# A change to a kernel

A Trainium2 kernel in raw Bass. Each change is traced through the code before it is run; then its result is given, and at the end why.

## The inputs

From the reference program:

~~~python
kernel_name = 'mk_flamingo_gated_d1_seqx_r2_0bf9e9'
~~~

The reference program's inputs, by name, type and shape:

~~~text
x: float32 [16, 256, 1024]
ctx_512: float32 [16, 256, 256]
g_xattn: float32 [1]
g_ffn: float32 [1]
L0_ffn_w_cls: float32 [64, 1024]
L0_ffn_bias: float32 [64]
L0_ffn_w_gate_up: float32 [32, 1024, 1024]
L0_ffn_w_down: float32 [32, 512, 1024]
~~~

## The kernel

This version passes the check below. Parts that the changes do not touch are left out, as marked.

~~~python
from contextlib import ExitStack
import concourse.bass as bass
from concourse import mybir
F32 = mybir.dt.float32
F16 = mybir.dt.float16
I32 = mybir.dt.int32
U32 = mybir.dt.uint32
ALU = mybir.AluOpType
ACT = mybir.ActivationFunctionType
AXX = mybir.AxisListType.X
P = 128
D = 32
G = 4
KV = 8
NH = G * KV
S = 256
T2 = S // P
H = NH * D
KB = H // P
NROUTED = 32
NALL = 64
TOPK = 8
CAP = 512
CT = CAP // P
FF = 512
FB = FF // P
ROUTE_SCALE = 1.5
LN_EPS = 1e-5
ROUTE_EPS = 1e-20
XS_SCALE = 64.0
C_SCALE = 16.0
W_SCALE = 256.0
A_SCALE = 32.0
M_SCALE = 32768.0
P_LOG = 12
NO_SLOT = float(1 << 20)
TR_P, TR_R = 12, 6
CHUNKS = FB + 2
WRING = 3
class Tally:
    def __init__(self, engine, sem, base=0):
        self.engine, self.sem, self.base, self.n = engine, sem, base, 0
    def add(self, instruction):
        instruction.then_inc(self.sem, 1)
        self.n += 1
        return self.base + self.n
    def wait(self, value=None):
        self.engine.wait_ge(self.sem, self.base + self.n if value is None else value)
    def close(self, steps):
        assert self.n == steps, (self.n, steps)
def gated_block_kernel(nc, x, ctx_512, g_xattn, g_ffn, w_cls, bias, w_gate_up, w_down, out, nb=16, ne=NROUTED):
    ntok = nb * S
    x_v = x.rearrange("b (t p) h -> b p t h", p=P)
    c_v = ctx_512.rearrange("b (t p) h -> b p t h", p=P)
# ... lines 55 to 58 left out
    pairs = nc.dram_tensor("pairs", [ntok, 2 * H], F16).ap()
    lists = nc.dram_tensor("lists", [NROUTED * CAP, 2], I32).ap()
    pairs_v = pairs.rearrange("(b t p) h -> b p t h", p=P, t=T2)
    lists_v = lists.rearrange("(e p c) w -> e p (c w)", p=P, c=CT)
    lists_all = lists.rearrange("(p a) w -> p (a w)", p=P)
    with ExitStack() as whole:
        stack = [whole]
        def sb(name, shape, dt=F32):
            return stack[-1].enter_context(nc.sbuf_tensor(name, shape, dt))
        def sem(name):
            return whole.enter_context(nc.semaphore(name))
        psum = whole.enter_context(nc.psum_tensor("psum", [P, 8, 512], F32))
        ident = sb("ident", [P, P], F16)
        wraw = sb("wraw", [P, WRING, 2048])
        wpair = sb("wpair", [P, WRING, 2, 2048], F16)
        first = ExitStack()
        stack.append(first)
        x1 = sb("x1", [P, T2, H])
        xr = sb("xr", [P, T2, H])
        xn = sb("xn", [P, T2, H])
        cx = sb("cx", [P, T2, KV, D])
        qd = sb("qd", [P, T2, NH, 3, D], F16)
        kd = sb("kd", [P, 2, T2, KV, 98], F16)
# ... lines 82 to 170 left out
        pool_order = sem("pool_order")
# ... lines 172 to 185 left out
        t_full, t_free = sem("t_full"), sem("t_free")
# ... lines 187 to 202 left out
        def fills_p(b):
            return 0 if isinstance(b, int) and b == 0 else (TR_P + TR_R) * (b - 1) + TR_P
        def fills_r(b):
            last = isinstance(b, int) and b == nb - 1
            return (TR_P + TR_R) * b + (TR_P if last else 2 * TR_P)
        def fill_q(b, kv):
            return fills_p(b) + 2 + kv + (1 if kv >= 6 else 0)
        def fill_m(b, hf):
            return fills_p(b) + (11 if hf else 8)
        def loops(eng, step):
            step(0, 0, False)
            with eng.Fori(0, (nb - 2) // 2) as i:
                step(2 * i + 1, 1, False)
                step(2 * i + 2, 0, False)
            step(nb - 1, 1, True)
        def loops2(eng, step):
            step(0, 0, False)
            with eng.Fori(0, (ne - 2) // 2) as i:
                step(2 * i + 1, 1, False)
                step(2 * i + 2, 0, False)
            step(ne - 1, 1, True)
        def is_first(b):
            return isinstance(b, int) and b == 0
        def apart(eng):
            spare = spares.setdefault(eng.engine, None) or eng.alloc_register("spare")
            if spares[eng.engine] is None:
                eng.reg_mov(spare, 0)
            spares[eng.engine] = spare
            eng.reg_add(spare, spare, 0)
        spares = {}
        block = whole.enter_context(nc.Block())
        @block.sync
        def _(sp):
            sp.dma_start(gates[:, 0:1], g_xattn.rearrange("(a b) -> a b", a=1).to_broadcast([P, 1])).then_inc(small_in, 16)
            sp.dma_start(gates[:, 1:2], g_ffn.rearrange("(a b) -> a b", a=1).to_broadcast([P, 1])).then_inc(small_in, 16)
            sp.dma_start(bias_b[:], bias.rearrange("(a b) -> a b", a=1).to_broadcast([P, NALL])).then_inc(small_in, 16)
            sp.dma_start(wcraw, w_cls).then_inc(small_in, 16)
            sp.dma_start(x1[:], x_v[0]).then_inc(x1_in, 16)
            sp.dma_start(cx[:], c_v[0].rearrange("p t (k d) -> p t k d", d=D)).then_inc(cx_in, 16)
            sp.wait_ge(consts, 1)
            sp.dma_start(lists_all, empty[:].rearrange("p a w -> p (a w)")).then_inc(lists_set, 16)
            def load_next(b):
                sp.wait_ge(qd_ready, b)
                sp.wait_ge(kd_ready, b)
                sp.dma_start(x1[:], x_v[b]).then_inc(x1_in, 16)
                sp.dma_start(cx[:], c_v[b].rearrange("p t (k d) -> p t k d", d=D)).then_inc(cx_in, 16)
            def maxima(b, par):
                for hf in range(2):
                    sp.wait_ge(x_free, fill_m(b, hf) + 1)
                    if not is_first(b) and not (isinstance(b, int) and b < 2):
                        sp.wait_ge(t_full, 16 * (b - 1))
                    hs = hf * NH // 2
                    for part in range(2):
                        sp.dma_start(qs[96 + part:97 + part, par, hs:hs + NH // 2, :],
                                     mrow[16 * part:16 * part + 16, hf, :]).then_inc(mrow_in[hf], 16)
            def store(b):
                sp.wait_ge(x2_ready, b + 1)
                sp.dma_start(o_v[b], x2[:]).then_inc(x2_out, 16)
                sp.wait_ge(xs_ready, b + 1)
                sp.dma_start(pairs_v[b], xs[:].rearrange("p t a h -> p t (a h)")).then_inc(pairs_out, 16)
            def step(b, par, last):
                if not is_first(b):
                    store(b - 1)
                    sp.wait_ge(x2_ready, b)
                sp.dma_start(xr[:], x_v[b]).then_inc(xr_in, 16)
                if not last:
                    if not (isinstance(b, int) and b == nb - 2):
                        pass
                    maxima(b + 1, 1 - par)
            load_next_limit = nb
            maxima(0, 0)
            def full_step(b, par, last):
                if not last and not (isinstance(b, int) and b >= load_next_limit - 1):
                    load_next(b + 1)
                step(b, par, last)
            loops(sp, full_step)
            store(nb - 1)
            def weights(e, i):
                r = i % WRING
                n = CHUNKS * e + i
                if not (isinstance(n, int) and n < WRING):
                    sp.wait_ge(wpair_lo, n - WRING + 1)
                if i < FB:
# ... lines 286 to 292 left out
            def get_slots(e, par):
                if not (isinstance(e, int) and e < 2):
                    sp.wait_ge(added, 16 * CT * (e - 1))
                sp.dma_start(slots[:, par].rearrange("p c w -> p (c w)"), lists_v[e]).then_inc(slots_in[par], 16)
            for i in range(WRING):
                weights(0, i)
            sp.wait_ge(lists_out, 16 * T2 * TOPK * nb)
            sp.wait_ge(stage1, 4)
            sp.wait_ge(x2_out, 16 * nb)
            sp.wait_ge(pairs_out, 16 * nb)
            get_slots(0, 0)
            def step2(e, par, last):
                if not last:
                    get_slots(e + 1, 1 - par)
                for i in range(WRING, CHUNKS):
                    weights(e, i)
                if not last:
                    for i in range(WRING):
                        weights(e + 1, i)
            loops2(sp, step2)
            sp.wait_ge(added, 16 * CT * ne)
        @block.gpsimd
        def _(pool):
            def const(ins):
                ins.then_inc(pool_order, 1)
                pool_n[0] += 1
                pool.wait_ge(pool_order, pool_n[0])
            pool_n = [0]
            const(pool.iota(empty[:], pattern=[[0, NROUTED * CT], [0, 2]], base=int(NO_SLOT), channel_multiplier=0))
            pool.memset(ident[:], 0.0).then_inc(consts, 1)
            pool.wait_ge(consts, 1)
            const(pool.affine_select(out=ident[:], in_=ident[:], compare_op=ALU.not_equal, fill=1.0, base=0,
                                     pattern=[[-1, P]], channel_multiplier=1))
            const(pool.memset(ones[:], 1.0))
            const(pool.affine_select(out=tri[:], in_=ones[:], compare_op=ALU.is_gt, fill=0.0, base=0,
                                     pattern=[[1, P]], channel_multiplier=-1))
            const(pool.iota(iota_e[:], pattern=[[1, NROUTED]], base=0, channel_multiplier=0,
                            allow_small_or_imprecise_dtypes=True))
            const(pool.iota(slot0[:], pattern=[[CAP, NROUTED]], base=-int(NO_SLOT), channel_multiplier=0,
                            allow_small_or_imprecise_dtypes=True))
            const(pool.iota(token[:], pattern=[[P, T2], [0, TOPK]], base=0, channel_multiplier=1,
                            allow_small_or_imprecise_dtypes=True))
            const(pool.memset(half[:], -0.5))
            const(pool.memset(pbias[:], P_LOG * 0.6931471805599453))
            const(pool.memset(carry[:], 0.0))
            const(pool.memset(kd[:], 1.0))
            const(pool.memset(ks[96:98, :, :, :], M_SCALE))
            pool.memset(half[:], -0.5).then_inc(consts, 1)
            pool.wait_ge(consts, 2)
            def power(which, n):
                pool.wait_ge(var_ready, n)
                pool.tensor_tensor(rstd[:, which], veps[:, which], half[:], ALU.pow).then_inc(rstd_ready, 1)
            def norm1(b):
                power(0, 1 if is_first(b) else 2 * b)
            def norm2(b, last=False):
                power(1, 2 * b + 3 - (1 if last else 0))
            def low_probs(b, kv):
                u = 16 * b + 2 * kv + 1
                pool.wait_ge(phi_ready, u + 1)
                if not (isinstance(u, int) and u < 4):
                    pool.wait_ge(v_full, 8 * b + kv - 1)
                r = (2 * kv + 1) % 4
                pool.tensor_tensor(plo[:, r], prob[:, 1], phi[:, r], ALU.subtract).then_inc(plo_pool, 1)
            def scatter(b, n0, n1):
                if n0 == 0:
                    pool.wait_ge(entry_ready, b + 1)
                    apart(pool)
                for n in range(n0, n1):
                    pool.indirect_dma_start(
                        out=lists, out_offset=bass.IndirectOffsetOnAxis(ap=dest[:, n:n + 1].bitcast(U32), axis=0),
                        in_=entry[:, n, :], in_offset=None, bounds_check=NROUTED * CAP - 1,
                        oob_is_err=False).then_inc(lists_out, 16)
            def step(b, par, last):
                if not is_first(b):
                    norm2(b - 1)
                if not last:
                    norm1(b + 1)
                for kv in range(KV):
                    low_probs(b, kv)
                    if not is_first(b) and kv >= 4:
                        scatter(b - 1, (kv - 4) * 4, (kv - 3) * 4)
            norm1(0)
            pool.wait_ge(lists_set, 16)
            loops(pool, step)
            norm2(nb - 1, True)
            scatter(nb - 1, 0, T2 * TOPK)
            pool.wait_ge(lists_out, 16 * T2 * TOPK * nb)
            pool.memset(slots[:], 0).then_inc(stage1, 1)
            pool.wait_ge(stage1, 4)
            pool.wait_ge(pairs_out, 16 * nb)
            pool.wait_ge(x2_out, 16 * nb)
            pool.memset(xg[:], 0.0).then_inc(pool_order, 1)
            pool.wait_ge(pool_order, pool_n[0] + 1)
            def gather(e, par):
                pool.wait_ge(slots_in[par], 8 * e + 16 if par == 0 else 8 * (e + 1))
                if not is_first(e):
                    pool.wait_ge(gt_full, 8 * e)
                apart(pool)
                for c in range(CT):
                    pool.indirect_dma_start(
                        out=xg[:, c].rearrange("p a h -> p (a h)"), out_offset=None, in_=pairs,
                        in_offset=bass.IndirectOffsetOnAxis(ap=slots[:, par, c, 0:1].bitcast(U32), axis=0),
                        bounds_check=ntok - 1, oob_is_err=False).then_inc(gathered, 16)
            def add(e, par):
                if not is_first(e):
                    pool.wait_ge(added, 16 * CT * e)
                for c in range(CT):
                    pool.wait_ge(y_free, 8 * e + 5 + c)
                    apart(pool)
                    pool.indirect_dma_start(
                        out=o_rows, out_offset=bass.IndirectOffsetOnAxis(ap=slots[:, par, c, 0:1].bitcast(U32), axis=0),
                        in_=ys[:, c, :], in_offset=None, bounds_check=ntok - 1, oob_is_err=False,
                        compute_op=ALU.add).then_inc(added, 16)
            def step2(e, par, last):
                if not last:
                    gather(e + 1, 1 - par)
                add(e, par)
            gather(0, 0)
            loops2(pool, step2)
            pool.wait_ge(added, 16 * CT * ne)
        @block.scalar
        def _(act):
            act.wait_ge(small_in, 64)
            act.activation(tgate[:], gates[:], ACT.Tanh).then_inc(setup_act, 1)
            act.activation(wcpair[:, 0, :], wcraw, ACT.Copy, scale=W_SCALE).then_inc(setup_act, 1)
            act.wait_ge(consts, 2)
            def hi_q(b):
                act.wait_ge(nmr_ready, 1 if is_first(b) else 2 * b)
                if not is_first(b):
                    act.wait_ge(x_full, fill_q(b - 1, KV - 1) + 1)
                for t in range(T2):
                    for c in range(2):
                        act.activation(qd[:, t, :, c, :], x1[:, t].rearrange("p (h d) -> p h d", d=D), ACT.Identity,
                                       scale=rstd[:, 0, t:t + 1], bias=nmr[:, 0, t:t + 1]).then_inc(qhi_ready, 1)
            def hi_k(b, par):
                act.wait_ge(cx_in, 16 * (b + 1))
                if not (isinstance(b, int) and b < 2):
                    act.wait_ge(v_full, 8 * (b - 1))
                for c in (0, 2):
                    act.activation(kd[:, par, :, :, c * D:(c + 1) * D], cx[:], ACT.Copy, scale=C_SCALE).then_inc(khi_ready, 1)
            def hi_x(b, last=False):
                act.wait_ge(nmr_ready, 2 * b + 3 - (1 if last else 0))
                if not is_first(b):
                    act.wait_ge(x_full, fills_r(b - 1) + 4)
                    act.wait_ge(pairs_out, 16 * b)
                for t in range(T2):
                    act.activation(xs[:, t, 0, :], x2[:, t], ACT.Identity, scale=rstd[:, 1, t:t + 1],
                                   bias=nmr[:, 1, t:t + 1]).then_inc(xhi_ready, 1)
            def k_stack(b, par):
                for u in range(2):
                    act.wait_ge(x_full, fills_p(b) + u + 1)
                    act.activation(ks[0:96, par, 4 * u:4 * u + 4, :].rearrange("p k s -> p (k s)"), ps_x16[0:96, :],
                                   ACT.Copy).then_inc(x_free, 1)
            def q_stack(b, par, kv):
                act.wait_ge(x_full, fill_q(b, kv) + 1)
                if kv == 0 and not (isinstance(b, int) and b < 2):
                    act.wait_ge(t_full, 16 * (b - 1))
                act.activation(qs[0:96, par, G * kv:G * kv + G, :].rearrange("p k s -> p (k s)"), ps_x16[0:96, :],
                               ACT.Copy).then_inc(x_free, 1)
            def m_rows(b, hf):
                act.wait_ge(x_full, fill_m(b, hf) + 1)
                if not is_first(b):
                    act.wait_ge(mrow_in[hf], 32 * b)
                act.activation(mrow[:, hf, :], ps_x16[0:32, 0:S], ACT.Copy).then_inc(x_free, 1)
            def x_stack(b):
                for u in range(4):
                    t, part = u // 2, u % 2
                    act.wait_ge(x_full, fills_r(b) + u + 1)
                    act.activation(xt[:, part, t].rearrange("p k s -> p (k s)"), ps_x16[:, :],
                                   ACT.Copy).then_inc(x_free, 1)
            def router_exp(b):
                act.wait_ge(lneg_ready, b + 1)
                for t in range(T2):
                    act.activation(lexp[:, t], lg[:, t], ACT.Exp, bias=lneg[:, t:t + 1],
                                   scale=1.0 / (XS_SCALE * W_SCALE)).then_inc(lexp_ready, 1)
            def exps(b, kv):
                for tt in range(2):
                    u = 2 * kv + tt
                    n = 16 * b + u
                    act.wait_ge(t_full, n + 1)
                    if not (isinstance(n, int) and n < 2):
                        act.wait_ge(plo_dve if tt == 0 else plo_pool, 8 * b + kv)
                    act.activation(prob[:, tt], ps_t[:, u % 2], ACT.Exp, bias=pbias[:],
                                   scale=1.0 / (XS_SCALE * C_SCALE * float(D) ** 0.5)).then_inc(t_free, 1)
# ... lines 477 to 483 left out
            def step(b, par, last):
                for kv in range(KV):
                    exps(b, kv)
                    if kv == 0 and not is_first(b):
                        hi_x(b - 1)
                    if kv == 1 and not last:
                        hi_q(b + 1)
                        hi_k(b + 1, 1 - par)
                    if kv == 1 and not is_first(b):
                        x_stack(b - 1)
                    if kv == 2 and not is_first(b):
                        router_exp(b - 1)
                    if kv == 4 and not last:
                        k_stack(b + 1, 1 - par)
                    if kv == 7 and not last:
                        m_rows(b + 1, 0)
                    if kv >= 4 and not last:
                        q_stack(b + 1, 1 - par, 2 * kv - 8)
                        q_stack(b + 1, 1 - par, 2 * kv - 7)
                if not last:
                    m_rows(b + 1, 1)
# ... lines 505 to 515 left out
            router_exp(nb - 1)
            act.wait_ge(lexp_ready, 2 * nb)
            act.activation(tgate[:, 0:1], pbias[:], ACT.Copy).then_inc(stage1, 1)
            act.wait_ge(stage1, 4)
            def split_hi(e, i):
                n = CHUNKS * e + i
                r = i % WRING
                act.wait_ge(w_in[r], 32 * (2 * e + i // WRING + 1))
                if i >= WRING:
                    act.wait_ge(gu_full, 2 * (FB * e + i - WRING + 1))
                elif not is_first(e):
                    if i == 0:
                        act.wait_ge(gu_full, 2 * FB * e)
                    else:
                        act.wait_ge(y_full, 8 * e - 8 + 4 * i)
                act.activation(wpair[:, r, 0], wraw[:, r], ACT.Copy, scale=W_SCALE).then_inc(wpair_hi, 1)
            def silu(e, j):
                n = FB * e + j
                act.wait_ge(gu_full, 2 * n + 1)
                if not (isinstance(n, int) and n < 2):
                    act.wait_ge(a32_ready, n - 1)
                act.activation(sg[:, j % 2], ps_gu[:, j % 2, 0], ACT.Silu, scale=1.0 / (XS_SCALE * W_SCALE)).then_inc(sg_ready, 1)
            def act_hi(e, j):
                n = FB * e + j
                act.wait_ge(a32_ready, n + 1)
                if not is_first(e) and j == 0:
                    act.wait_ge(y_full, 8 * e)
                act.activation(apair[:, 0, j], a32[:, j % 2], ACT.Copy).then_inc(ahi_ready, 1)
            def y_out(e, par, m):
                n, c = m // CT, m % CT
                act.wait_ge(y_full, 8 * e + m + 1)
                if not is_first(e) and n == 0 and c == 0:
                    act.wait_ge(added, 16 * CT * e)
                act.activation(ys[:, c, n * 512:(n + 1) * 512], ps_y[:, m % 2], ACT.Copy,
                               scale=slots[:, par, c, 1:2].bitcast(F32)).then_inc(y_free, 1)
            def step2(e, par, last):
                act.wait_ge(slots_in[par], 8 * e + 16 if par == 0 else 8 * (e + 1))
                for j in range(FB):
                    if j + 2 < CHUNKS:
                        split_hi(e, j + 2)
                    silu(e, j)
                    act_hi(e, j)
                for m in range(8):
                    if m == 0 and not last:
                        split_hi(e + 1, 0)
                    if m == 4 and not last:
                        split_hi(e + 1, 1)
                    y_out(e, par, m)
# ... lines 564 to 567 left out
        def _(dve):
            setup = Tally(dve, dve_order)
            def link(ins, tally):
                tally.add(ins)
                tally.wait()
            dve.wait_ge(setup_act, 2)
            dve.tensor_scalar(tg_at[:], tgate[:, 0:1], 1.0 / C_SCALE, None, ALU.mult).then_inc(setup_dve, 1)
            dve.tensor_scalar(tg_ff[:], tgate[:, 1:2], ROUTE_SCALE / (A_SCALE * W_SCALE), None, ALU.mult).then_inc(setup_dve, 1)
            dve.scalar_tensor_tensor(out=wcpair[:, 1, :], in0=wcraw, scalar=W_SCALE, in1=wcpair[:, 0, :],
                                     op0=ALU.mult, op1=ALU.subtract).then_inc(setup_dve, 1)
            for u in range(2):
                dve.wait_ge(wc_t, u + 1)
                dve.tensor_copy(wc[:, :, u, :], ps_x16[:, 0:KB * NALL].rearrange("p (k e) -> p k e", k=KB)).then_inc(setup_dve, 1)
            dve.wait_ge(consts, 2)
            dve.wait_ge(setup_dve, 5)
            def norm_stats(src, which, tally):
                for t in range(T2):
                    for c in range(2):
                        tally.add(dve.bn_stats(stats[:, which, t, c], src[:, t, 512 * c:512 * c + 512]))
                tally.wait()
                apart(dve)
                for t in range(T2):
                    tally.add(dve.bn_aggr(mv[:, which, t], stats[:, which, t]))
                tally.wait()
                scale = XS_SCALE ** -2
                dve.tensor_scalar(veps[:, which], mv[:, which, :, 1], scale, LN_EPS * scale, ALU.mult, ALU.add).then_inc(var_ready, 1)
            def norm_apply(src, which, n, tally):
                dve.wait_ge(rstd_ready, n)
                dve.scalar_tensor_tensor(out=nmr[:, which], in0=mv[:, which, :, 0], scalar=-1.0, in1=rstd[:, which],
                                         op0=ALU.mult, op1=ALU.mult).then_inc(nmr_ready, 1)
                dve.wait_ge(nmr_ready, n)
                for t in range(T2):
                    tally.add(dve.tensor_scalar(xn[:, t], src[:, t], rstd[:, which, t:t + 1], nmr[:, which, t:t + 1],
                                                ALU.mult, ALU.add))
                tally.wait()
            def stats_q(b, tally):
                dve.wait_ge(x1_in, 16 * (b + 1))
                norm_stats(x1, 0, tally)
            def low_q(b, tally):
                norm_apply(x1, 0, 1 if is_first(b) else 2 * b, tally)
                if not is_first(b):
                    dve.wait_ge(x_full, fill_q(b - 1, KV - 1) + 1)
                for t in range(T2):
                    dve.wait_ge(qhi_ready, 4 * b + 2 * t + 2)
                    ins = dve.tensor_tensor(qd[:, t, :, 2, :], xn[:, t].rearrange("p (h d) -> p h d", d=D),
                                            qd[:, t, :, 0, :], ALU.subtract)
                    if t == 0:
                        tally.add(ins)
                ins.then_inc(qd_ready, 1)
            def low_k(b, par):
                dve.wait_ge(khi_ready, 2 * b + 2)
                dve.scalar_tensor_tensor(out=kd[:, par, :, :, D:2 * D].rearrange("p t k d -> p (t k) d"),
                                         in0=cx[:].rearrange("p t k d -> p (t k) d"), scalar=C_SCALE,
                                         in1=kd[:, par, :, :, 0:D].rearrange("p t k d -> p (t k) d"),
                                         op0=ALU.mult, op1=ALU.subtract).then_inc(kd_ready, 1)
            def maxima(b, kv):
                for t in range(T2):
                    for pr in range(2):
                        n = 32 * b + 4 * kv + 2 * t + pr
                        dve.wait_ge(s_full, n + 1)
                        if kv == 0 and t == 0 and pr == 0 and not is_first(b):
                            dve.wait_ge(mpair_ready, 2 * b)
                        h = G * kv + 2 * pr
                        dve.tensor_reduce(mx[:, t, h:h + 2], ps_s[:, pr].rearrange("p (h s) -> p h s", h=2),
                                          AXX, ALU.max).then_inc(s_free, 1)
            def max_pairs(b, hf, tally):
                dve.wait_ge(s_free, 32 * b + 16 * (hf + 1))
                if not is_first(b):
                    dve.wait_ge(x_full, fill_m(b - 1, hf) + 1)
                src = mx[:, :, hf * 16:hf * 16 + 16]
                link(dve.tensor_scalar(mpair[:, hf, :, 0, :], src, -1.0 / M_SCALE, None, ALU.mult), tally)
                dve.scalar_tensor_tensor(out=mpair[:, hf, :, 1, :], in0=src, scalar=-1.0 / M_SCALE,
                                         in1=mpair[:, hf, :, 0, :], op0=ALU.mult, op1=ALU.subtract).then_inc(mpair_ready, 1)
            def low_probs(b, kv):
                u = 16 * b + 2 * kv
                dve.wait_ge(phi_ready, u + 1)
                if not (isinstance(u, int) and u < 4):
                    dve.wait_ge(v_full, 8 * b + kv - 1)
                r = (2 * kv) % 4
                dve.tensor_tensor(plo[:, r], prob[:, 0], phi[:, r], ALU.subtract).then_inc(plo_dve, 1)
            def heads_out(b, kv, tally):
                dve.wait_ge(v_full, 8 * b + kv + 1)
                link(dve.reciprocal(recip[:], ps_v[:, :, :, D]), tally)
                dve.tensor_tensor(at[:, :, G * kv:G * kv + G, :], ps_v[:, :, :, 0:D],
                                  recip[:].unsqueeze(3).to_broadcast([P, T2, G, D]), ALU.mult).then_inc(v_free, 1)
            def residual(b, tally, last=False):
                dve.wait_ge(xr_in, 16 * (b + 1))
                dve.wait_ge(v_free, 8 * (b + 1))
                if not is_first(b):
                    dve.wait_ge(x2_out, 16 * b)
                    dve.wait_ge(xs_ready, b)
                dve.scalar_tensor_tensor(out=x2[:].rearrange("p t h -> p (t h)"), in0=at[:].rearrange("p t h d -> p (t h d)"),
                                         scalar=tg_at[:], in1=xr[:].rearrange("p t h -> p (t h)"),
                                         op0=ALU.mult, op1=ALU.add).then_inc(x2_ready, 1)
                dve.wait_ge(x2_ready, b + 1)
                norm_stats(x2, 1, tally)
            def low_x(b, tally, last=False):
                norm_apply(x2, 1, 2 * b + 3 - (1 if last else 0), tally)
                for t in range(T2):
                    dve.wait_ge(xhi_ready, 2 * b + t + 1)
                    ins = dve.tensor_tensor(xs[:, t, 1], xn[:, t], xs[:, t, 0], ALU.subtract)
                    if t == 0:
                        tally.add(ins)
                ins.then_inc(xs_ready, 1)
            def bc(ap, shape):
                return ap.to_broadcast(shape)
            def router_a(b, tally):
                dve.wait_ge(x_full, fills_r(b) + 5)
                dve.tensor_reduce(lg[:], ps_x[:, 0:2 * T2 * NALL].rearrange("p (t a e) -> p t e a", t=T2, a=2),
                                  AXX, ALU.add).then_inc(x_free, 1)
                dve.wait_ge(x_free, fills_r(b) + 5)
                link(dve.tensor_reduce(lmax[:], lg[:], AXX, ALU.max), tally)
                dve.tensor_scalar(lneg[:], lmax[:], -1.0 / (XS_SCALE * W_SCALE), None, ALU.mult).then_inc(lneg_ready, 1)
            def router_b(b, tally):
                dve.wait_ge(lexp_ready, 2 * b + 2)
                link(dve.tensor_reduce(lsum[:], lexp[:], AXX, ALU.add), tally)
                link(dve.reciprocal(lrec[:], lsum[:]), tally)
                link(dve.tensor_tensor(score[:], lexp[:], bc(lrec[:].unsqueeze(2), [P, T2, NALL]), ALU.mult), tally)
                link(dve.tensor_tensor(biased[:], score[:], bc(bias_b[:].unsqueeze(1), [P, T2, NALL]), ALU.add), tally)
                apart(dve)
                for t in range(T2):
                    tally.add(dve.max(top[:, t], biased[:, t]))
                tally.wait()
                apart(dve)
                for t in range(T2):
                    tally.add(dve.max_index(topi[:, t], top[:, t], biased[:, t]))
                    tally.add(dve.match_replace(left[:, t], top[:, t], biased[:, t], -1e30))
                tally.wait()
                dve.tensor_tensor(mask[:], left[:], biased[:], ALU.not_equal).then_inc(mask_ready, 1)
                tally.add(dve.tensor_copy(topf[:], topi[:]))
                dve.wait_ge(mask_ready, b + 1)
                link(dve.tensor_tensor(wsel[:], score[:], mask[:], ALU.mult), tally)
                tally.add(dve.tensor_reduce(wsum[:, :, 0], wsel[:], AXX, ALU.add))
                tally.add(dve.tensor_reduce(wzero[:, :, 0], wsel[:, :, NROUTED:], AXX, ALU.add))
# ... lines 702 to 705 left out
                tally.wait()
                link(dve.tensor_scalar(wsum[:], wsum[:], ROUTE_EPS, None, ALU.add), tally)
                link(dve.reciprocal(wrec[:], wsum[:]), tally)
                link(dve.tensor_tensor(wzero[:], wzero[:], wrec[:], ALU.mult), tally)
                link(dve.tensor_scalar(wzero[:], wzero[:], ROUTE_SCALE, 1.0, ALU.mult, ALU.add), tally)
                link(dve.scalar_tensor_tensor(out=wfac[:, :, 0], in0=wzero[:, :, 0], scalar=tg_ff[:], in1=wrec[:, :, 0],
                                              op0=ALU.mult, op1=ALU.mult), tally)
                link(dve.tensor_tensor(coef[:], wsel[:, :, 0:NROUTED], bc(wfac[:], [P, T2, NROUTED]), ALU.mult), tally)
            def router_c(b, tally):
                dve.wait_ge(x_full, fills_r(b) + 6)
# ... lines 716 to 719 left out
                link(dve.scalar_tensor_tensor(out=place[:], in0=pos[:], scalar=float(CAP), in1=place[:],
                                              op0=ALU.is_lt, op1=ALU.mult), tally)
                for w, src in ((0, place), (1, coef)):
                    for t in range(T2):
                        tally.add(dve.tensor_tensor(pick[:, w, t], hot[:, t], bc(src[:, t].unsqueeze(1), [P, TOPK, NROUTED]), ALU.mult))
                tally.wait()
                link(dve.tensor_reduce(picked[:], pick[:].rearrange("p w t k e -> p w (t k) e"), AXX, ALU.add), tally)
                if not is_first(b):
                    dve.wait_ge(lists_out, 16 * T2 * TOPK * b)
                tally.add(dve.tensor_scalar(dest[:], picked[:, 0], NO_SLOT, None, ALU.add))
                tally.add(dve.tensor_copy(entry[:, :, 1].bitcast(F32), picked[:, 1]))
                link(dve.tensor_copy(entry[:, :, 0], token[:].rearrange("p t k -> p (t k)")), tally)
                dve.tensor_scalar(token[:], token[:], float(S), None, ALU.add).then_inc(entry_ready, 1)
                dve.wait_ge(entry_ready, b + 1)
            N_RES, N_LOWX, N_RA, N_RB, N_RC = 6, 3, 1, 21, 11
            N_R = N_RES + N_LOWX + N_RA + N_RB + N_RC
            N_P = 6 + 3 + 2
            N_V = KV
            def orders(b):
                if is_first(b):
                    return N_P
                return N_P + (N_P + N_V) + (N_P + N_V + N_R) * (b - 1)
            def step(b, par, last):
                tally = Tally(dve, dve_order, orders(b))
                for kv in range(KV):
                    if kv == 0 and not is_first(b):
                        residual(b - 1, tally)
                    low_probs(b, kv)
                    if kv == 0 and not is_first(b):
                        low_x(b - 1, tally)
                    if kv == 0 and not last:
                        stats_q(b + 1, tally)
                    if kv == 1 and not last:
                        low_q(b + 1, tally)
                        low_k(b + 1, 1 - par)
                    if kv > 0:
                        heads_out(b, kv - 1, tally)
                    if kv == 2 and not is_first(b):
                        router_a(b - 1, tally)
                    if kv == 3 and not is_first(b):
                        router_b(b - 1, tally)
                    if kv == 4 and not is_first(b):
                        router_c(b - 1, tally)
                    if kv >= 4 and not last:
                        maxima(b + 1, 2 * kv - 8)
                        maxima(b + 1, 2 * kv - 7)
                    if kv == 6 and not last:
                        max_pairs(b + 1, 0, tally)
                if not last:
                    max_pairs(b + 1, 1, tally)
                heads_out(b, KV - 1, tally)
                tally.close((0 if last else N_P) + N_V + (0 if is_first(b) else N_R))
            tally = Tally(dve, dve_order, 0)
            stats_q(0, tally)
# ... lines 774 to 790 left out
            def split_lo(e, i):
                n = CHUNKS * e + i
                r = i % WRING
                dve.wait_ge(wpair_hi, n + 1)
                dve.scalar_tensor_tensor(out=wpair[:, r, 1], in0=wraw[:, r], scalar=W_SCALE, in1=wpair[:, r, 0],
                                         op0=ALU.mult, op1=ALU.subtract).then_inc(wpair_lo, 1)
            def take_t(e, par, u):
                c, part = u // 2, u % 2
                dve.wait_ge(gt_full, 8 * e + u + 1)
                dve.tensor_copy(xgt[:, par, part, :, c * P:(c + 1) * P],
                                ps_g16[u % 2].rearrange("p (k t) -> p k t", k=KB)).then_inc(gt_free, 1)
            def gate_up(e, j):
                n = FB * e + j
                dve.wait_ge(gu_full, 2 * n + 2)
                dve.wait_ge(sg_ready, n + 1)
                if not (isinstance(n, int) and n < 2):
                    dve.wait_ge(alo_ready, n - 1)
                dve.scalar_tensor_tensor(out=a32[:, j % 2], in0=ps_gu[:, j % 2, 1],
                                         scalar=A_SCALE / (XS_SCALE * W_SCALE), in1=sg[:, j % 2],
                                         op0=ALU.mult, op1=ALU.mult).then_inc(a32_ready, 1)
            def act_lo(e, j):
                n = FB * e + j
                dve.wait_ge(ahi_ready, n + 1)
                dve.tensor_tensor(apair[:, 1, j], a32[:, j % 2], apair[:, 0, j], ALU.subtract).then_inc(alo_ready, 1)
            def step2(e, par, last):
                for j in range(FB):
                    if j + 2 < CHUNKS:
                        split_lo(e, j + 2)
                    gate_up(e, j)
                    act_lo(e, j)
                if not last:
                    for u in range(8):
                        take_t(e + 1, 1 - par, u)
                    split_lo(e + 1, 0)
                    split_lo(e + 1, 1)
# ... lines 826 to 831 left out
        def _(pe):
# ... lines 833 to 842 left out
            def take_bank(n):
                if not (isinstance(n, int) and n == 0):
                    pe.wait_ge(x_free, n)
            def k_transpose(b, par):
                pe.wait_ge(kd_ready, b + 1)
                for u in range(2):
                    take_bank(fills_p(b) + u)
                    for k in range(4):
                        for t in range(T2):
                            mm = pe.transpose(ps_x16[0:96, k * S + t * P:k * S + (t + 1) * P], kd[:, par, t, 4 * u + k, 0:96], ident[:])
                    mm.then_inc(x_full, 1)
            def q_transpose(b, kv):
                if kv == 0:
                    pe.wait_ge(qd_ready, b + 1)
                take_bank(fill_q(b, kv))
                for g in range(G):
                    for t in range(T2):
                        mm = pe.transpose(ps_x16[0:96, g * S + t * P:g * S + (t + 1) * P],
                                          qd[:, t, G * kv + g].rearrange("p c d -> p (c d)"), ident[:])
                mm.then_inc(x_full, 1)
            def m_transpose(b, hf):
                pe.wait_ge(mpair_ready, 2 * b + hf + 1)
                take_bank(fill_m(b, hf))
                for t in range(T2):
                    mm = pe.transpose(ps_x16[0:32, t * P:(t + 1) * P], mpair[:, hf, t].rearrange("p a h -> p (a h)"), ident[:])
                mm.then_inc(x_full, 1)
# ... lines 869 to 881 left out
            def scores_t(b, par, kv):
                if kv % 4 == 0:
                    pe.wait_ge(mrow_in[kv // 4], 32 * (b + 1))
                for tt in range(2):
                    n = 16 * b + 2 * kv + tt
                    if not (isinstance(n, int) and n < 2):
                        pe.wait_ge(t_free, n - 1)
                    for pr in range(2):
                        h = G * kv + 2 * pr
                        mm = pe.matmul(ps_t[:, tt, 512 * pr:512 * pr + 512], ks[0:98, par, kv, tt * P:(tt + 1) * P],
                                       qs[0:98, par, h:h + 2, :], start=True, stop=True)
                    mm.then_inc(t_full, 1)
            def values(b, par, kv):
                pe.wait_ge(plo_dve, 8 * b + kv + 1)
# ... lines 896 to 911 left out
            def x_transpose(b, us):
                for u in us:
                    t, part = u // 2, u % 2
                    if u == 0:
                        pe.wait_ge(xs_ready, b + 1)
                    take_bank(fills_r(b) + u)
                    for k in range(KB):
                        mm = pe.transpose(ps_x16[:, k * P:(k + 1) * P], xs[:, t, part, k * P:(k + 1) * P], ident[:])
                    mm.then_inc(x_full, 1)
            def logits(b):
                take_bank(fills_r(b) + 4)
                for t in range(T2):
                    for part in range(2):
                        for k in range(KB):
                            mm = pe.matmul(ps_x[:, t * 2 * NALL:(t + 1) * 2 * NALL], xt[:, part, t, k, :],
                                           wc[:, k].rearrange("p a e -> p (a e)"), start=(part == 0 and k == 0),
                                           stop=(part == 1 and k == KB - 1))
                mm.then_inc(x_full, 1)
            def counts(b):
                pe.wait_ge(mask_ready, b + 1)
                take_bank(fills_r(b) + 5)
                m0, m1 = mask[:, 0, 0:NROUTED], mask[:, 1, 0:NROUTED]
                n = NROUTED
                pe.matmul(ps_x[:, 0:n], tri[:], m0, start=True, stop=True)
                pe.matmul(ps_x[:, n:2 * n], ones[:], m0, start=True, stop=False)
                pe.matmul(ps_x[:, n:2 * n], tri[:], m1, start=False, stop=True)
                pe.matmul(ps_x[:, 2 * n:3 * n], ones[:], m0, start=True, stop=False)
                pe.matmul(ps_x[:, 2 * n:3 * n], ones[:], m1, start=False, stop=True).then_inc(x_full, 1)
            def step(b, par, last):
                for kv in range(KV):
                    scores_t(b, par, kv)
                    if kv == 1 and not is_first(b):
                        x_transpose(b - 1, range(4))
                    if kv == 2 and not is_first(b):
                        logits(b - 1)
                    if kv > 0:
                        values(b, par, kv - 1)
                    if kv == 4 and not is_first(b):
                        counts(b - 1)
                    if kv == 4 and not last:
                        k_transpose(b + 1, 1 - par)
                    if kv >= 4 and not last:
                        if kv == 7:
                            m_transpose(b + 1, 0)
                        q_transpose(b + 1, 2 * kv - 8)
                        scores(b + 1, 1 - par, 2 * kv - 8)
                        q_transpose(b + 1, 2 * kv - 7)
                        scores(b + 1, 1 - par, 2 * kv - 7)
                values(b, par, KV - 1)
                if not last:
                    m_transpose(b + 1, 1)
# ... lines 963 to 972 left out
            counts(nb - 1)
            pe.wait_ge(x_free, fills_r(nb - 1) + 6)
            pe.transpose(ps_x16[0:32, 0:P], ident[:, 0:32], ident[:]).then_inc(stage1, 1)
            pe.wait_ge(stage1, 4)
            def t_rows(e, us):
                for u in us:
                    c, part = u // 2, u % 2
                    if u == 0:
                        pe.wait_ge(gathered, 16 * CT * (e + 1))
                    n = 8 * e + u
                    if not (isinstance(n, int) and n < 2):
                        pe.wait_ge(gt_free, n - 1)
                    for k in range(KB):
                        mm = pe.transpose(ps_g16[u % 2][:, k * P:(k + 1) * P], xg[:, c, part, k * P:(k + 1) * P], ident[:])
                    mm.then_inc(gt_full, 1)
            TERMS = ((0, 0), (0, 1), (1, 0))
            def up(e, par, j):
                n = FB * e + j
                pe.wait_ge(wpair_lo, CHUNKS * e + j + 1)
                if not (isinstance(n, int) and n < 2):
                    pe.wait_ge(a32_ready, n - 1)
                w = wpair[:, j % WRING].rearrange("p a (k h f) -> p a k h f", k=KB, h=2)
                for h in range(2):
                    for k in range(KB):
                        for a, c in TERMS:
                            mm = pe.matmul(ps_gu[:, j % 2, h], w[:, a, k, h, :], xgt[:, par, c, k, :],
                                           start=(k == 0 and (a, c) == (0, 0)), stop=(k == KB - 1 and a == 1))
                    mm.then_inc(gu_full, 1)
# ... lines 1001 to 1015 left out
            def step2(e, par, last):
                for j in range(FB):
                    up(e, par, j)
                if not last:
                    t_rows(e + 1, range(8))
                for n2 in range(2):
                    down(e, n2)
# ... lines 1023 to 1025 left out
_INS = ['x', 'ctx_512', 'g_xattn', 'g_ffn', 'L0_ffn_w_cls', 'L0_ffn_bias', 'L0_ffn_w_gate_up', 'L0_ffn_w_down']
_OUTS = [((16, 256, 1024), 'float32')]
def kernel(**inputs):
# ... lines 1029 to 1034 left out
    for name in _INS:
        a = _np.ascontiguousarray(inputs[name])
        arrays[f"in_{name}_dram"] = a
        args.append(nc.dram_tensor(f"in_{name}_dram", a.shape, _mybir.dt.from_np(a.dtype), kind="ExternalInput").ap())
    for i, (shape, dtype) in enumerate(_OUTS):
        dt = _mybir.dt.from_np(_np.dtype(dtype))
        args.append(nc.dram_tensor(f"out_{i}_dram", shape, dt, kind="ExternalOutput").ap())
# ... lines 1042 to 1045 left out
~~~

## The check

Each version is built for the chip and then run in the instruction-level simulator with its race detector on. The run must end, and the outputs must be finite and agree with the reference within bounds. A version can fail by a data race, a semaphore race, a deadlock, NaN or inf, wrong values, a read of memory that it has not written, or a refusal by the build. The simulator fills memory that was never written with NaN and refuses most reads of bytes that still belong to an earlier tile. The race detector takes semaphore waits and drains, with what follows from them, as order. Queue order serves between TensorE's matmuls and transposes, except in the row-tile case below; on another engine it does not order a compute instruction's write after an earlier compute instruction's read, whatever the distance. It also counts as data races, when nothing orders them, two engines on one PSUM bank and 32-partition quadrant, reads included; two matmuls from different row tiles of one tiling mode into one bank and quadrant; and two Pool instructions in which different Q7 cores both read or both write the same 16 partitions, the cores being counted from each operand's start partition. A wait on an engine's compute instruction covers its earlier compute instructions. Most reads of SBUF or PSUM bytes last written under another tensor's name are refused, padding included.

## Change 1, to the kernel above

~~~diff
--- before.py
+++ after.py
@@ -69,6 +69,7 @@
             return whole.enter_context(nc.semaphore(name))
         psum = whole.enter_context(nc.psum_tensor("psum", [P, 8, 512], F32))
         ident = sb("ident", [P, P], F16)
+        spare = sb("spare", [P, 4])
         wraw = sb("wraw", [P, WRING, 2048])
         wpair = sb("wpair", [P, WRING, 2, 2048], F16)
         first = ExitStack()
@@ -223,13 +224,6 @@
             step(ne - 1, 1, True)
         def is_first(b):
             return isinstance(b, int) and b == 0
-        def apart(eng):
-            spare = spares.setdefault(eng.engine, None) or eng.alloc_register("spare")
-            if spares[eng.engine] is None:
-                eng.reg_mov(spare, 0)
-            spares[eng.engine] = spare
-            eng.reg_add(spare, spare, 0)
-        spares = {}
         block = whole.enter_context(nc.Block())
         @block.sync
         def _(sp):
@@ -249,8 +243,6 @@
             def maxima(b, par):
                 for hf in range(2):
                     sp.wait_ge(x_free, fill_m(b, hf) + 1)
-                    if not is_first(b) and not (isinstance(b, int) and b < 2):
-                        sp.wait_ge(t_full, 16 * (b - 1))
                     hs = hf * NH // 2
                     for part in range(2):
                         sp.dma_start(qs[96 + part:97 + part, par, hs:hs + NH // 2, :],
@@ -333,12 +325,17 @@
             const(pool.iota(token[:], pattern=[[P, T2], [0, TOPK]], base=0, channel_multiplier=1,
                             allow_small_or_imprecise_dtypes=True))
             const(pool.memset(half[:], -0.5))
+            const(pool.memset(spare[:, 3:4], 0.0))
             const(pool.memset(pbias[:], P_LOG * 0.6931471805599453))
             const(pool.memset(carry[:], 0.0))
             const(pool.memset(kd[:], 1.0))
             const(pool.memset(ks[96:98, :, :, :], M_SCALE))
             pool.memset(half[:], -0.5).then_inc(consts, 1)
             pool.wait_ge(consts, 2)
+            n0 = pool_n[0]
+            def carry_wait(n):
+                pool.wait_ge(pool_order, n0 + n)
+                pool.tensor_tensor(spare[:, 2:3], spare[:, 3:4], spare[:, 3:4], ALU.mult).then_inc(pool_order, 1)
             def power(which, n):
                 pool.wait_ge(var_ready, n)
                 pool.tensor_tensor(rstd[:, which], veps[:, which], half[:], ALU.pow).then_inc(rstd_ready, 1)
@@ -356,7 +353,7 @@
             def scatter(b, n0, n1):
                 if n0 == 0:
                     pool.wait_ge(entry_ready, b + 1)
-                    apart(pool)
+                    carry_wait(b)
                 for n in range(n0, n1):
                     pool.indirect_dma_start(
                         out=lists, out_offset=bass.IndirectOffsetOnAxis(ap=dest[:, n:n + 1].bitcast(U32), axis=0),
@@ -382,23 +379,24 @@
             pool.wait_ge(pairs_out, 16 * nb)
             pool.wait_ge(x2_out, 16 * nb)
             pool.memset(xg[:], 0.0).then_inc(pool_order, 1)
-            pool.wait_ge(pool_order, pool_n[0] + 1)
+            n0 += nb + 1
+            pool.wait_ge(pool_order, n0)
             def gather(e, par):
                 pool.wait_ge(slots_in[par], 8 * e + 16 if par == 0 else 8 * (e + 1))
                 if not is_first(e):
                     pool.wait_ge(gt_full, 8 * e)
-                apart(pool)
+                carry_wait((CT + 1) * e)
                 for c in range(CT):
                     pool.indirect_dma_start(
                         out=xg[:, c].rearrange("p a h -> p (a h)"), out_offset=None, in_=pairs,
                         in_offset=bass.IndirectOffsetOnAxis(ap=slots[:, par, c, 0:1].bitcast(U32), axis=0),
                         bounds_check=ntok - 1, oob_is_err=False).then_inc(gathered, 16)
-            def add(e, par):
+            def add(e, par, last):
                 if not is_first(e):
                     pool.wait_ge(added, 16 * CT * e)
                 for c in range(CT):
                     pool.wait_ge(y_free, 8 * e + 5 + c)
-                    apart(pool)
+                    carry_wait((CT + 1) * e + c + (2 if not last else 1))
                     pool.indirect_dma_start(
                         out=o_rows, out_offset=bass.IndirectOffsetOnAxis(ap=slots[:, par, c, 0:1].bitcast(U32), axis=0),
                         in_=ys[:, c, :], in_offset=None, bounds_check=ntok - 1, oob_is_err=False,
@@ -406,7 +404,7 @@
             def step2(e, par, last):
                 if not last:
                     gather(e + 1, 1 - par)
-                add(e, par)
+                add(e, par, last)
             gather(0, 0)
             loops2(pool, step2)
             pool.wait_ge(added, 16 * CT * ne)
@@ -580,12 +578,14 @@
                 dve.tensor_copy(wc[:, :, u, :], ps_x16[:, 0:KB * NALL].rearrange("p (k e) -> p k e", k=KB)).then_inc(setup_dve, 1)
             dve.wait_ge(consts, 2)
             dve.wait_ge(setup_dve, 5)
+            def carry_wait(tally):
+                tally.add(dve.memset(spare[:, 0:1], 0.0))
             def norm_stats(src, which, tally):
                 for t in range(T2):
                     for c in range(2):
                         tally.add(dve.bn_stats(stats[:, which, t, c], src[:, t, 512 * c:512 * c + 512]))
                 tally.wait()
-                apart(dve)
+                carry_wait(tally)
                 for t in range(T2):
                     tally.add(dve.bn_aggr(mv[:, which, t], stats[:, which, t]))
                 tally.wait()
@@ -684,11 +684,11 @@
                 link(dve.reciprocal(lrec[:], lsum[:]), tally)
                 link(dve.tensor_tensor(score[:], lexp[:], bc(lrec[:].unsqueeze(2), [P, T2, NALL]), ALU.mult), tally)
                 link(dve.tensor_tensor(biased[:], score[:], bc(bias_b[:].unsqueeze(1), [P, T2, NALL]), ALU.add), tally)
-                apart(dve)
+                carry_wait(tally)
                 for t in range(T2):
                     tally.add(dve.max(top[:, t], biased[:, t]))
                 tally.wait()
-                apart(dve)
+                carry_wait(tally)
                 for t in range(T2):
                     tally.add(dve.max_index(topi[:, t], top[:, t], biased[:, t]))
                     tally.add(dve.match_replace(left[:, t], top[:, t], biased[:, t], -1e30))
@@ -731,9 +731,9 @@
                 link(dve.tensor_copy(entry[:, :, 0], token[:].rearrange("p t k -> p (t k)")), tally)
                 dve.tensor_scalar(token[:], token[:], float(S), None, ALU.add).then_inc(entry_ready, 1)
                 dve.wait_ge(entry_ready, b + 1)
-            N_RES, N_LOWX, N_RA, N_RB, N_RC = 6, 3, 1, 21, 11
+            N_RES, N_LOWX, N_RA, N_RB, N_RC = 7, 3, 1, 23, 11
             N_R = N_RES + N_LOWX + N_RA + N_RB + N_RC
-            N_P = 6 + 3 + 2
+            N_P = 7 + 3 + 2
             N_V = KV
             def orders(b):
                 if is_first(b):
~~~

### Trace

1. The hunks, in order.
 - a: a new SBUF tensor `spare` [P, 4] F32 in the outer stack.
 - b: `apart` (a register add) and `spares` are removed.
 - c: SP `maxima` loses `wait_ge(t_full, 16 * (b - 1))` before the DMA into `qs[96:98, par]`.
 - d: Pool gains a const memset of `spare[:, 3:4]`, `n0 = pool_n[0]` and `carry_wait(n)`, which waits for `pool_order` >= n0 + n, multiplies column 3 into column 2 and adds 1 to `pool_order`.
 - e: `scatter` calls `carry_wait(b)`.
 - f: `n0 += nb + 1` after the `xg` memset.
 - g: `gather` calls `carry_wait((CT + 1) * e)`.
 - h: `add` takes `last` and calls `carry_wait((CT + 1) * e + c + (2 if not last else 1))`.
 - i: DVE `carry_wait(tally)`, a memset of `spare[:, 0:1]`, once in `norm_stats` and twice in `router_b`.
 - j: N_RES 6→7, N_RB 21→23, N_P first term 6→7.

2. Hunks a and d, operands. `spare` takes 16 bytes a partition of data, a small growth. Column 3 is written by a Pool `const(...)`, which waits on its own increment, so it holds 0.0 under the name `spare` before the first multiply. Column 2 is only written. Column 0 is written by DVE only. The Pool product is a plain fp32 SBUF op, which the Trainium skill's GPSIMD page allows; PSUM is not touched. The columns are disjoint, so DVE and Pool do not meet.

3. Hunk c. Does the DMA into `qs[96:98, par]` for block b still follow the `scores_t` matmuls of block b-2, which read `qs[0:98, par]`? The remaining wait is `x_free >= fill_m(b, hf) + 1`, an increment that comes from ACT `m_rows(b, hf)`. On ACT, `q_stack(b, par, 0)` comes earlier (kv == 4 against kv == 7) and holds `act.wait_ge(t_full, 16 * (b - 1))` for b >= 2.
 - b = 2: ACT waits for 16, which is all of block 0, before any fill from `fill_q(2, 0)` on is released.
 - b = 9: it waits for 128, blocks 0 to 7.
 - b = 15: it waits for 224, blocks 0 to 13.

 PE takes bank n only at x_free >= n, so the count cannot pass the fill of `q_stack(b, 0)` without that ACT instruction. The order is carried transitively through ACT, and the removed wait was redundant.

4. Hunks i and j, counts. `norm_stats` now adds 4 bn_stats, 1 memset and 2 bn_aggr, 7 in all. `residual` adds nothing else, so N_RES = 7. N_P is stats_q 7, low_q 2 + 1, max_pairs 2, which is 7 + 3 + 2. `router_b` gains two, 21 to 23, on top of a passing total, although part of it (lines 702 to 705) is not printed. `tally.close` therefore balances as far as the printed lines show. Successive memsets of column 0 are each followed by a `tally.wait()` that includes them, so the rewrites are ordered.

5. Hunk e, with Nc for the value of `pool_n[0]` after the consts. `n0` is Nc at that point; the second `half` memset goes to `consts`, not `pool_order`. The parameter `n0` of `scatter` shadows only inside `scatter`; `carry_wait` uses the outer one.
 - scatter(0, 0, 4): waits Nc + 0, leaves Nc + 1.
 - scatter(8, 0, 4): waits Nc + 8, eight having gone before, leaves Nc + 9.
 - tail scatter(15, 0, 16): waits Nc + 15, leaves Nc + 16.

 Each call with second argument 0 occurs once per block, at kv == 4 or in the tail. Every wait equals the count already issued, so this hunk is exact.

6. Hunk f. The `xg` memset makes `pool_order` Nc + 17. With nb = 16, `n0` becomes Nc + 17 and the wait is met exactly. Call this value B.

7. Hunks g and h. Do the constants follow Pool's actual program order? That order is gather(0), then for step2(0): gather(1), add(0) c = 0..3; for step2(1): gather(2), add(1); and so on. Each `carry_wait` adds one.
 - gather(0): waits B + 5*0 = B; the count is B; it leaves B + 1.
 - gather(1), from `gather(e + 1, 1 - par)` with e = 0: inside, e = 1, so it waits B + 5*1 = B + 5. Only the gather(0) increment has gone before, so the count is B + 1.
 - add(0), c = 0: waits B + 0 + 0 + 2 = B + 2, which presumes that two gathers have run.

 The add formula is right. Before add(e) there are e + 2 gathers and 4e adds, 5e + 2; in the last step there are e + 1 gathers and 4e adds, 5e + 1 (e = 31: 156). Before gather(e), for e >= 1, there are e gathers and 4(e - 1) adds, which is 5e - 4: 1 for e = 1, 6 for e = 2, 151 for e = 31. The code asks for 5, 10 and 155. It overstates by four, as though add(e - 1) had preceded gather(e), but `step2` issues gather first.

8. Can anything else lift `pool_order` from B + 1 to B + 5? Every printed increment of it is on Pool: the consts, the `xg` memset and `carry_wait`. The four missing ones are those of add(0), which stand after the wait in the same Pool stream. The wait belongs to Pool's own sequence, so add(0) is never reached. Lines left out in the other engines' blocks are not guessed at; the Pool block is printed whole from its first line to its last.

9. Consequences of the stall. gather(1) issues no indirect DMA, so `gathered` stays at 64. PE `t_rows(1, ...)` waits for `gathered` >= 128, DVE `take_t(1, ...)` waits on `gt_full` behind it, and `added` stays 0. The final waits for `added` at 16 * CT * ne are never met. The other waits in front of this point for e = 1 are met: `slots_in[1]` >= 8 + 8, since SP's `get_slots(1, 1)` skips its wait for `added`, and `gt_full` >= 8, since expert 0's rows were gathered and transposed.

10. Possible earlier faults. Lines 55 to 58, 505 to 515, 774 to 790 and 826 to 831 are not printed, so whether any still uses `apart` or a tally literal cannot be read. Nothing printed races in stage 1: hunk c closed through ACT, the DVE memsets are ordered by the tally waits, and the scatter counts match. The first fault shown is the self-wait at gather(1), certain on every schedule because one engine waits for its own later instructions. The forecast is a hang at the start of the expert stage.

Verdict before the run: it deadlocks (chance of passing: 3 in 100).

### Result

The version deadlocked.

~~~text
DeadlockException: Deadlock detected!
simulate(): machine quiescent with 20 timeline(s) still parked — deadlock:
  core 0 I-1951: parked on SemWait { wait: SyncWait { sync_type: semaphore, id: 160, ant_name: Some("y_full"), wait_mode: sem_ge_imm, wait_value: Some(1), wait_reg: None }, receive_overhead_ns: 8 }
  core 0 I-3781: parked on SemWait { wait: SyncWait { sync_type: semaphore, id: 153, ant_name: Some("gt_full"), wait_mode: sem_ge_imm, wait_value: Some(9), wait_reg: None }, receive_overhead_ns: 7 }
[cut]
~~~

## Trying a fix

Step 7 found this fault. In the cut message, `gt_full` 9 is 8 * 1 + 0 + 1 in `take_t(1, ...)`; `y_full` 1 fits `y_out(0, ...)`, because PE's `t_rows(1, ...)` precedes `down(0, ...)`. The gather count must be 0 first, then 5e - 4.

~~~diff
--- before.py
+++ after.py
@@ -386,5 +386,5 @@
                 if not is_first(e):
                     pool.wait_ge(gt_full, 8 * e)
-                carry_wait((CT + 1) * e)
+                carry_wait(0 if is_first(e) else (CT + 1) * e - CT)
                 for c in range(CT):
                     pool.indirect_dma_start(
~~~

The waits become B for gather(0), B + 1 for gather(1), B + 6 for gather(2) and B + 151 for gather(31), each equal to the count already issued. The add constants already match 5e + 2, or 5e + 1 in the last step. No increment or byte of space is added. The remaining risk is a race or wrong value in the expert stage that the stall hid; the printed waits for it are otherwise those of the passing kernel. Chance of passing: 93 in 100.

The patched version passed the check.

The pass confirms the gather constants together with the scatter and add constants, and shows no fault behind the stall; the patched version was not run on a chip. The patch cures the fault: each gather now waits for exactly the count already issued, so it adds no excess order and gives up no part of the change. No other printed `carry_wait` needs mending. Hunk c passed only along with the rest, so no run tested it alone.

## Why change 1 failed

The deciding rule comes from the code: an engine's wait cannot be met by its own later increments, so the count must be reachable from its increments in front of the wait and from increments of other engines that do not depend on what follows the wait. Before the change `apart` stood here, a register add with no semaphore, so the order of `gather` and `add` in `step2` did not matter to it. A chip would hang too: the Trainium skill's page on debugging hangs names an unsatisfiable set of semaphore waits as a cause.

The trace in hindsight. The forecast of the trace was right. Step 7 decided it, and step 8 showed that only later Pool instructions could raise the count. Step 9's chain agrees with the parks in the message. The printed part shows only waits behind the stall, not Pool's own wait on `pool_order`; that one is read from the code. The patched version leaves the SP wait removed, and the DVE tallies and the scatter and add constants unchanged, so the check accepts them together, as steps 3 to 7 argued. It also settles step 10's doubt about unprinted lines for the simulator. Step 4 relied on an unseen part of `router_b`, which the pass supports.

To carry over. When a semaphore that one engine alone raises, and itself waits on, gets closed-form wait values, count the increments issued before each call in the loop's actual order, including calls for the next trip placed ahead of this trip's. A value above that count deadlocks.
